# A change to a kernel

A Trainium2 kernel in raw Bass. Each change is traced through the code before it is run; then its result is given, and at the end why.

## The inputs

The reference program's inputs, by name, type and shape:

~~~text
x: float32 [16, 56, 128]
ctx_1024: float32 [16, 1500, 128]
L0_attn_Wqk_t: float32 [128, 128]
L0_attn_Wv_t: float32 [128, 128]
L0_attn_Wo_t: float32 [128, 128]
L0_attn_tau_t: float32 [16, 1, 1]
L0_attn_Wqk_c: float32 [128, 128]
L0_attn_Wv_c: float32 [128, 128]
L0_attn_Wo_c: float32 [128, 128]
L0_attn_tau_c: float32 [8, 1, 1]
L0_attn_ln1_w: float32 [128]
L0_attn_ln1_b: float32 [128]
L0_attn_ln2_w: float32 [128]
L0_attn_ln2_b: float32 [128]
L0_attn_gamma1: float32 [128]
L0_attn_gamma2: float32 [128]
L0_xattn_wq: float32 [128, 128]
L0_xattn_bq: float32 [128]
L0_xattn_wk: float32 [128, 128]
L0_xattn_bk: float32 [128]
L0_xattn_wv: float32 [128, 128]
L0_xattn_bv: float32 [128]
L0_xattn_wo: float32 [128, 128]
L0_xattn_bo: float32 [128]
L0_ffn_gate_w: float32 [8, 128]
L0_ffn_wg: float32 [8, 512, 128]
L0_ffn_wu: float32 [8, 512, 128]
L0_ffn_wd: float32 [8, 128, 512]
~~~

## The kernel

This version passes the check below. Parts that the changes do not touch are left out, as marked.

~~~python
from contextlib import ExitStack
import numpy as np
import concourse.bass as bass
from concourse import mybir
F32 = mybir.dt.float32
F32R = mybir.dt.float32r
ALU = mybir.AluOpType
ACT = mybir.ActivationFunctionType
AX = mybir.AxisListType
B, N, D, S = 16, 56, 128, 1500
H, DH = 16, 8
CH, CD = 8, 16
E, I = 8, 512
EPS = 1e-5
PAIRS = B // 2
PITCH = 64
HQ = H * N
HALF = HQ // 2
KT, KR = 12, S // 12
KC = 3
KW = S // KC
QT7 = HQ // 128
IT = I // 128
GH = 4
GROUPS = H // GH
SHIFT_ROW = 3 * GH * DH
# ... lines 27 to 33 stand in the diff
DUMP = BLANK + EXTRA * TILE
SLOTS = DUMP + 2 * PAIRS * 2 * (PITCH - N)
WIDTH = D + 2
U32 = mybir.dt.uint32
# ... lines 38 to 43 left out
        self.engine, self.sem, self.n = engine, sem, 0
    def mark(self, instruction):
        instruction.then_inc(self.sem, 1)
        self.n += 1
# ... lines 48 to 52 left out
def shape_constants():
    row = np.arange(128)
    ident = np.eye(128)
    head = (row[:, None] // DH == np.arange(H)[None, :]) * 1.0
    den = (row[:, None] == 32 * (row[None, :] // 32) + 16) * 1.0
    quarter = (row[:, None] // DH % 4 == np.arange(4)[None, :]) * 1.0
    block = np.where(row[:, None] % BLOCK // CD == np.arange(BLOCK)[None, :] // CD, 0.0, OFF_BLOCK)
    before = np.broadcast_to((np.arange(E)[None, :] < np.arange(E)[:, None]) * 1.0, (128, E, E)).reshape(128, -1)
    valid = (row[:, None] % PITCH < N) * 1.0
    lower = (row[:, None] < row[None, :]) * 1.0
    ids = np.concatenate([128 * PAIRS * k + row[:, None] * PAIRS + np.arange(PAIRS)[None, :] for k in range(2)], axis=1)
# ... lines 64 to 72 stand in the diff
        lots.append(a.astype(np.float32))
        n += a.shape[1]
    return np.concatenate(lots, axis=1), at
def build(nc, x_in, ctx_in, mats_in, rows_in, cols_in, gate_in, consts_in, const_at, wgu_in, wd_in, slots_in, out):
    ctx = ExitStack()
    with ctx:
        def sb(name, shape, dt=F32):
            return ctx.enter_context(nc.sbuf_tensor(name, shape, dt))
        def sem(name):
            return ctx.enter_context(nc.semaphore(name))
        PS = ctx.enter_context(nc.psum_tensor("PS", [128, 8, 512], F32))
        slots = nc.dram_tensor("slots", (SLOTS, WIDTH), F32, kind="Internal").ap()
        parts = nc.dram_tensor("parts", (2 * 128 * PAIRS + SLOTS, D), F32, kind="Internal").ap()
        X = sb("X", [128, PAIRS, D])
        mats = sb("mats", [128, len(MATS) - S1_MATS, D])
        rows = sb("rows", [128, len(ROWS), D])
        cols = sb("cols", [128, len(COLS)])
        gate = sb("gate", [128, E])
        consts = sb("consts", [128, consts_in.shape[1]])
# ... lines 92 to 94 left out
        C = {n: consts[:, a:a + w] for n, (a, w) in const_at.items()}
# ... lines 96 to 107 left out
        dve_steps = sem("dve_steps")
# ... lines 109 to 131 left out
        def layernorm(dve, step, number, src, dst, ready):
            take_moments(step, src)
            dve.wait_ge(rstd_ready, number + 1)
            normed(dst, src, rstd, ready)
        def power(pool, number, dst, factor, added, pairs=slice(0, PAIRS)):
            nc.gpsimd.tensor_scalar(dst[:, pairs], moments[:, pairs, 1], factor, added, ALU.mult, ALU.add
                                    ).then_inc(eps_added, 1)
            pool.wait_ge(eps_added, number + 2)
            nc.gpsimd.tensor_tensor(dst[:, pairs], dst[:, pairs], minus_half[:, pairs], ALU.pow).then_inc(rstd_ready, 1)
        def layernorm_power(pool, number, pairs=slice(0, PAIRS)):
            pool.wait_ge(moments_ready, number)
# ... lines 143 to 161 left out
        stack_loaded = [sem("stack_loaded_0"), sem("stack_loaded_1")]
        k_projected = sem("k_projected")
# ... lines 164 to 169 left out
        STACK_DMAS = 3 * GROUPS
# ... lines 171 to 177 left out
        def project_keys(pe, b, j, u, c, bank=MISC):
            if c == 0:
                pe.wait_ge(ctx_loaded[j], 16 * (u + 1))
            nc.tensor.matmul(bank[:, 0:KW], MAT["wk"], ctxT[:, j, KW * c:KW * c + KW], start=True, stop=True
                             ).then_inc(k_projected, 1)
# ... lines 183 to 190 left out
        def read_keys(act, b, j, u, c, bank=MISC):
            if later(b, 1):
                act.wait_ge(k_lo_ready, KC * (b - 1) + c + 1)
            act.wait_ge(k_projected, KC * b + c + 1)
            k = slice(KW * c, KW * c + KW)
            if c == 0 and later(b, 2):
                act.wait_ge(stack_loaded[j], 16 * STACK_DMAS * u)
                act.wait_ge(max_scored, QT7 * KC * (b - 1))
            nc.scalar.activation(k_hi[:, j, k], bank[:, 0:KW], ACT.Identity, bias=COL["bk"]).then_inc(k_hi_ready, 1)
            nc.scalar.activation(k_full[:, k], bank[:, 0:KW], ACT.Identity, bias=COL["bk"]).then_inc(k_ready, 1)
        def split_keys(pool, b, j, u):
            if later(b, 2):
                pool.wait_ge(stack_loaded[j], 16 * STACK_DMAS * u)
            for c in range(KC):
                pool.wait_ge(k_ready, KC * b + c + 1)
# ... lines 206 to 208 left out
        def read_values(dve, b, j, c, bank=MISC):
            dve.wait_ge(v_projected, KC * b + c + 1)
            if c == 0 and later(b, 2):
                dve.wait_ge(pv_done, KT * (b - 1))
            nc.vector.tensor_tensor(
# ... lines 214 to 216 left out
                .broadcast_to([KR, 4, H // 2, 2 * DH]), ALU.add).then_inc(v_ready, 1)
# ... lines 218 to 220 left out
        def sb1(name, shape, dt=F32):
            return s1.enter_context(nc.sbuf_tensor(name, shape, dt))
        with s1:
# ... lines 224 to 301 left out
            with nc.Block() as block:
# ... lines 303 to 365 left out
                def _(act):
# ... lines 367 to 369 left out
                    for c in range(2):
                        act.wait_ge(y_turned, c + 1)
                        nc.scalar.activation(T[:, c * 512:(c + 1) * 512], PS[:, c, :], ACT.Identity,
                                             bias=COL["ln1_b"], scale=COL["ln1_w"]).then_inc(y_copied, 1)
                    for c in range(2):
                        act.wait_ge(qk_projected, c + 1)
                        nc.scalar.copy(qkT[:, c * 512:(c + 1) * 512], PS[:, 6 + c, :]).then_inc(qk_read, 1)
# ... lines 377 to 387 left out
                    for k in range(4):
                        last = nc.scalar.activation(wo_quarter[:, k, :], wo_scaled[:, 0, :], ACT.Copy,
                                                    scale=C["quarter"][:, k:k + 1])
# ... lines 391 to 409 left out
                    def copy_tokens(c):
                        act.wait_ge(y_turned, c + 3)
                        once = PS[:, c, :].rearrange("p (b n) -> p b n", n=PITCH).unsqueeze(2)
                        nc.scalar.activation(T2[:, 8 * c:8 * c + 8, :, :], once.broadcast_to([128, B // 2, 2, PITCH]),
                                             ACT.Identity, bias=COL["ln2_b"], scale=COL["ln2_w"]).then_inc(y_copied, 1)
# ... lines 415 to 426 left out
                    def copy_values(c):
                        act.wait_ge(vc_projected, c + 1)
                        nc.scalar.copy(qkT[:, c * 512:(c + 1) * 512], PS[:, 6, :]).then_inc(vc_ready, 1)
                    def exp_gram(c):
                        act.wait_ge(gram_shift, c + 1)
                        part = attn[:, 8 * c:8 * c + 8, :]
                        nc.scalar.activation(part, part, ACT.Exp, scale=-1.0).then_inc(gram_exp, 1)
# ... lines 434 to 455 left out
                def _(dve):
# ... lines 457 to 471 left out
                    def scale_tokens(c):
                        part = slice(c * 512, (c + 1) * 512)
# ... lines 474 to 498 left out
                    def normalise(p, j):
                        dve.wait_ge(exp_ready, p + 1)
                        tile = by_head(probs[:, p % PROBS, :])
                        nc.vector.tensor_reduce(out=row_sum[:, j, :], in_=tile, axis=AX.X, op=ALU.add).then_inc(sum_done, 1)
# ... lines 503 to 533 left out
                    def norm_tokens(number, pairs):
                        dve.wait_ge(rstd_ready, number + 1)
# ... lines 536 to 560 left out
                    def shift_gram(c):
                        part, least = attn[:, 8 * c:8 * c + 8, :], gmin[:, 8 * c:8 * c + 8]
# ... lines 563 to 571 left out
                    def weights_of(c):
                        part, total = attn[:, 8 * c:8 * c + 8, :], gsum[:, 8 * c:8 * c + 8]
# ... lines 574 to 604 left out
                def _(pe):
                    def turn_tokens(number, c):
                        pe.wait_ge(y_ready, 2 * number + c + 1)
                        for p in range(4):
                            last = nc.tensor.transpose(PS[:, c, 128 * p:128 * p + 128], Y[:, 4 * c + p, :], C["ident"])
# ... lines 610 to 623 left out
                    def logit_products(p, j):
# ... lines 625 to 629 left out
                        for g in range(GROUPS):
                            r = slice(32 * g, 32 * g + 32)
                            for e in range(2):
                                rows_ = slice(PITCH * e, PITCH * e + PITCH)
                                tokens = slice(128 * p + PITCH * e, 128 * p + PITCH * e + PITCH)
# ... lines 635 to 760 left out
                    project_keys(pe, 0, 0, 0, 2, SPARE)
                    for c in range(2):
                        project_values(pe, 0, 0, 0, c, VALUE_BANKS[c])
                    mix(1)
# ... lines 765 to 782 stand in the diff
        with s2, s3:
            EARLY = 8
            MAX_PLACES = [(2, 0, 2), (0, 0, 0), (1, 2, 0), (1, 0, 0), (0, 1, 0), (1, 0, 1),
                          (1, 0, 0), (1, 0, 0), (1, 0, 0), (2, 1, 1), (0, 0, 1), (0, 1, 1)]
# ... lines 787 to 789 left out
            HALF_TILES = [slice(0, -(-HALF // 128)), slice(-(-HALF // 128), QT7)]
            HALF_ROWS = HALF_TILES[0].stop
            TURNING_BANKS = [4, 5, 7]
            assert sum(map(sum, MAX_PLACES)) == QT7 * KC
# ... lines 794 to 803 left out
            def bank_turns():
                bank_of, uses = {}, 0
                for t in range(KT):
                    first, second, third = max_chunks(t)
# ... lines 808 to 821 left out
            def turn_bank(b, a):
                return bank("turn", a) if later(b, 1) else MISC
# ... lines 824 to 826 left out
            k_stack = sb2("k_stack", [SHIFT_ROW + 1, 2, GROUPS, S], F32R)
# ... lines 828 to 832 left out
            chunk_max = sb2("chunk_max", [128, QT7, KC])
            P = sb2("P", [KR, RING, HQ])
            ones_row = P[:, :, :].rearrange("p a n -> p (a n)")[0:1, 0:S]
            neg_rows = sb2("neg_rows", [HALF_ROWS, 2, 2, 128], F32R)
# ... lines 837 to 843 stand in the diff
                return s3.enter_context(nc.sbuf_tensor(name, shape, dt))
            slot_rows = sb3("slot_rows", [128, 2, PAIRS, WIDTH])
            logit = sb3("logit", [128, PAIRS, E])
            weight = sb3("weight", [128, PAIRS, E])
            rank = sb3("rank", [128, PAIRS, E])
            best = sb3("best", [128, PAIRS])
            beats = sb3("beats", [128, PAIRS, E, E])
            ties = sb3("ties", [128, PAIRS, E, E])
            chosen = sb3("chosen", [128, 2, PAIRS, E])
            either = sb3("either", [128, PAIRS, E])
            so_far = sb3("so_far", [128, PAIRS, E])
            spots = sb3("spots", [128, 2, PAIRS, E])
            shares = sb3("shares", [128, 2, PAIRS, E])
            share = sb3("share", [128, 2, PAIRS])
            share_sum = sb3("share_sum", [128, PAIRS])
            spot = sb3("spot", [128, 2, PAIRS])
            slot_index = sb3("slot_index", [128, 2, PAIRS], U32)
            count = sb3("count", [128, E])
            more = sb3("more", [128, E])
            more_before = sb3("more_before", [128, E, E])
            begin = sb3("begin", [128, E])
            end = sb3("end", [128, E])
            base = sb3("base", [128, E])
            inside = sb3("inside", [128, EXTRA, E])
            below = sb3("below", [128, EXTRA, E])
# ... lines 869 to 885 stand in the diff
            routed = sem("routed")
            logits_read = sem("logits_read")
            route_shifted = sem("route_shifted")
            route_exp = sem("route_exp")
# ... lines 890 to 893 left out
            slots_ready = sem("slots_ready")
            placed = sem("placed")
            table_ready = sem("table_ready")
# ... lines 897 to 899 left out
            tokens_loaded = [sem(f"tokens_loaded_{i}") for i in range(ROWS_RING)]
            tokens_turned = sem("tokens_turned")
            tokens_copied = sem("tokens_copied")
            gate_done = sem("gate_done")
            gated_ready = sem("gated_ready")
            up_done = sem("up_done")
            hidden_ready = sem("hidden_ready")
            down_done = sem("down_done")
            results_ready = sem("results_ready")
            moved = [sem(f"moved_{i}") for i in range(ROWS_RING)]
# ... lines 910 to 937 left out
            s_done = sem("s_done")
# ... lines 939 to 944 left out
            x2_ready = sem("x2_ready")
# ... lines 946 to 955 left out
            with nc.Block() as block:
                @block.sync
                def _(sp):
                    def load_stack(b, j):
                        if isinstance(b, int) and b < 2:
                            sp.wait_ge(k_lo_ready, KC * (b + 1))
                        else:
                            sp.wait_ge(s_done, KT * (b - 1))
                        for q, part in enumerate((k_hi, k_lo, k_hi)):
                            for g in range(GROUPS):
                                sp.dma_start(k_stack[32 * q:32 * q + 32, j, g, :].bitcast(F32),
                                             part[32 * g:32 * g + 32, j, :].bitcast(F32)).then_inc(stack_loaded[j], 16)
# ... lines 968 to 980 left out
                    load_copies(slice(0, 2), first_copies_loaded)
                    sp.wait_ge(ones_ready, 1)
                    sp.dma_start(k_stack[SHIFT_ROW:SHIFT_ROW + 1, :, :, :].rearrange("p j g k -> p (j g) k").bitcast(F32),
                                 ones_row.unsqueeze(1).broadcast_to([1, 2 * GROUPS, S])).then_inc(ones_loaded, 16)
                    for a in range(2):
                        load_shift(0, 0, a)
                    sp.wait_ge(v_projected, KC)
                    load_ctx(sp, 2, 0)
                    sp.wait_ge(q_rest, 1)
                    load_copies(slice(2, B), copies_loaded)
                    def period(b, j, u):
                        if exists(b + 1, B):
                            load_stack(b + 1, 1 - j)
                            load_shift(b + 1, 1 - j, 0)
                        if exists(b + 3, B):
                            sp.wait_ge(v_projected, KC * (b + 2))
# ... lines 997 to 1032 stand in the diff
                        for k in range(2):
                            sp.dma_start(both_parts[:, k, pairs, :], by_rank[:, k, pairs, :]).then_inc(parts_loaded[h], 16)
                    for h, pairs in enumerate(halves):
                        sp.wait_ge(summed, h + 1)
# ... lines 1037 to 1039 left out
                def _(pool):
                    layernorm_power(pool, 4, slice(0, 1))
# ... lines 1042 to 1046 left out
                    layernorm_power(pool, 5, slice(1, PAIRS))
# ... lines 1048 to 1053 left out
                    def blocks(b, j):
                        q = q_hi[:, :].bitcast(F32).rearrange("p (b n) -> p b n", n=PITCH)[:, bass.ds(b, 1), 0:N]
# ... lines 1056 to 1059 left out
                    def stack_queries(b, j):
                        lay = [SHIFT_ROW, GROUPS, GH, N]
# ... lines 1062 to 1066 left out
                    def split_context(b, j, u):
                        pool.wait_ge(ctx_loaded[j], 16 * (u + 1))
                        if later(b, 3):
                            pool.wait_ge(k_projected, KC * b)
# ... lines 1071 to 1082 left out
                    pool.wait_ge(first_copies_loaded, 16 * STACK_DMAS)
# ... lines 1084 to 1086 left out
                    def period(b, j, u):
                        if exists(b + 1, B):
                            if later(b, 1):
                                pool.wait_ge(s_done, KT * b)
                            stack_queries(b + 1, 1 - j)
                        if exists(b + 2, B):
                            pool.wait_ge(max_scored, QT7 * KC * (b + 1))
# ... lines 1094 to 1097 left out
                        if isinstance(b, int) and b == 0:
                            pool.wait_ge(copies_loaded, 16 * STACK_DMAS)
                    split_context(2, 0, 1)
                    pipelined(pool, period, B)
                    def place_rows(c, pairs):
                        for p in pairs:
                            for k in range(2):
                                nc.gpsimd.indirect_dma_start(
                                    slots, bass.IndirectOffsetOnAxis(ap=slot_index[:, k, p:p + 1], axis=0),
                                    slot_rows[:, k, p, :], None).then_inc(placed, 16)
                    layernorm_power(pool, 6, slice(0, PAIRS - 1))
                    pool.wait_ge(y3_ready, 2)
                    pool.wait_ge(s_done, KT * (B - 1))
# ... lines 1111 to 1114 left out
                    pool.wait_ge(pv_done, KT * B)
                    pool.wait_ge(slots_ready, 1)
                    place_rows(0, range(0, 3))
                    layernorm_power(pool, 7, slice(PAIRS - 1, PAIRS))
                    place_rows(0, range(3, PAIRS - 1))
                    pool.wait_ge(rows_doubled, 2)
# ... lines 1121 to 1131 stand in the diff
                        act.wait_ge(y2_turned, c + 1)
                        nc.scalar.copy(dst, src).then_inc(y2_copied, 1)
                    nc.scalar.copy(wk_hi[:, :], MAT["wk"]).then_inc(wk_split, 1)
                    read_keys(act, 1, 1, 0, 0, FIRST_KEY_BANKS[0])
                    copy_y2(0, T[:, 0:2 * PITCH], PS[:, 1, 0:2 * PITCH])
                    for c in range(1, KC):
                        read_keys(act, 1, 1, 0, c, FIRST_KEY_BANKS[c])
                    act.wait_ge(shift_negated, 2)
                    for p in range(1, PAIRS):
                        last = nc.scalar.activation(Y2[:, p, :], X[:, p, :], ACT.Identity, bias=mean_shift[:, p:p + 1],
                                                    scale=rstd[:, p:p + 1])
                        if p in (3, PAIRS - 1):
                            last.then_inc(y2_rest, 1)
                    for c, part in enumerate(REST):
                        copy_y2(c + 1, T[:, part], PS[:, 6:8, :].rearrange("p a n -> p (a n)")[:, part])
                    for c, part in enumerate(REST):
                        act.wait_ge(q_projected, c + 2)
                        nc.scalar.activation(q_all[:, part], PS[:, 0:2, :].rearrange("p a n -> p (a n)")[:, part],
                                             ACT.Identity, bias=bq_scaled[:, :], scale=DH ** -0.5).then_inc(q_scaled, 1)
                        act.wait_ge(q_scaled, c + 1)
                        nc.scalar.copy(q_hi[:, part], q_all[:, part]).then_inc(q_rounded, 1)
# ... lines 1153 to 1158 left out
                    def exps(b, t):
                        act.wait_ge(s_done, KT * b + t + 1)
                        if later(b, 1) or t >= RING:
                            act.wait_ge(pv_done, KT * b + t - RING + 1)
                        nc.scalar.activation(P[:, t % RING, :].rearrange("p (a n) -> p a n", a=2),
                                             PS[0:KR, 2 * (t % 2):2 * (t % 2) + 2, 0:HALF], ACT.Exp).then_inc(p_ready, 1)
                    def copy_sums(b):
                        act.wait_ge(pv_done, KT * (b + 1))
                        act.wait_ge(o_scaled, b + 1)
                        nc.scalar.copy(heads_sum[:, :], OSUM).then_inc(o_copied, 1)
# ... lines 1169 to 1174 left out
                    def period(b, j, u):
                        for t in range(KT):
                            exps(b, t)
                            if isinstance(b, int) and b == B - 1 and t == 6:
                                exp_weights(0)
                            if exists(b + 2, B) and t in KEY_SLOTS:
                                c = KEY_SLOTS.index(t)
                                read_keys(act, b + 2, j, u + 1, c, bank("key", c))
                            if exists(b + 1, B) and t in TURN_SLOTS:
                                negate_rows(b + 1, 1 - j, u if j == 0 else u + 1, TURN_SLOTS.index(t))
# ... lines 1185 to 1213 stand in the diff
                    step = steps_of["dve"].again(dve)
                    step.mark(take_stats(X, range(1)))
                    step.wait()
                    join_stats(range(1))
# ... lines 1218 to 1224 left out
                    first = slice(0, 2 * PITCH)
                    dve.wait_ge(q_projected, 1)
                    step.mark(nc.vector.tensor_scalar(q_all[:, first], PS[:, 0, first], COL["bq"], DH ** -0.5,
                                                      ALU.add, ALU.mult))
                    step.wait()
                    step.mark(nc.vector.tensor_copy(q_hi[:, first], q_all[:, first]))
                    step.wait()
                    for a in range(2):
                        heads = slice(H // 2 * a, H // 2 * a + H // 2)
                        lay = [128, H // 2, N]
# ... lines 1235 to 1240 left out
                    def take_max(b, j, n):
                        dve.wait_ge(max_scored, QT7 * KC * b + n + 1)
# ... lines 1243 to 1245 left out
                    def join_max(b, a):
                        tiles = HALF_TILES[a]
                        dve.wait_ge(max_taken, QT7 * KC * b + tiles.stop * KC)
                        if later(b, 1):
                            dve.wait_ge(max_turned, 2 * b)
                        nc.vector.tensor_reduce(out=max_turn[:, a, 0:tiles.stop - tiles.start], in_=chunk_max[:, tiles, :],
                                                axis=AX.X, op=ALU.max).then_inc(max_ready, 1)
# ... lines 1253 to 1270 left out
                    def residual(u):
                        dve.wait_ge(out_done, u + 1)
                        nc.vector.tensor_tensor(X[:, bass.ds(u, 1), :], X[:, bass.ds(u, 1), :],
                                                OUT2.unsqueeze(1), ALU.add).then_inc(x2_ready, 1)
# ... lines 1275 to 1288 left out
                    def route(c):
# ... lines 1290 to 1315 left out
                            step.mark(nc.vector.tensor_scalar(so_far[:, 0, :], C["expert"], REGION / 128, None, ALU.mult))
# ... lines 1317 to 1351 left out
                        nc.vector.tensor_tensor(slot_index[:, :, pairs], spot[:, :, pairs],
                                                C["pads"].rearrange("p (k a) -> p k a", k=2)[:, :, pairs], ALU.add
                                                ).then_inc(slots_ready, 1)
                    def plan_extras():
                        region = C["expert"]
                        step.mark(nc.vector.scalar_tensor_tensor(count[:, :], region, -float(REGION), count[:, :], ALU.mult, ALU.add))
                        step.wait()
                        step.mark(nc.vector.tensor_scalar(more[:, :], count[:, :], float(TILE), None, ALU.is_gt))
                        for m in range(2, REGION // TILE):
                            step.wait()
                            step.mark(nc.vector.scalar_tensor_tensor(more[:, :], count[:, :], float(m * TILE), more[:, :],
                                                                     ALU.is_gt, ALU.add))
                        step.wait()
                        before = C["before"].rearrange("p (e f) -> p e f", e=E)
                        step.mark(nc.vector.tensor_tensor(more_before[:, :, :], before, more[:, :].unsqueeze(1).broadcast_to([128, E, E]),
                                                          ALU.mult))
                        step.wait()
                        step.mark(nc.vector.tensor_reduce(out=begin[:, :], in_=more_before[:, :, :], axis=AX.X, op=ALU.add))
                        step.wait()
                        nc.vector.tensor_tensor(end[:, :], begin[:, :], more[:, :], ALU.add)
                        step.mark(nc.vector.tensor_scalar(base[:, :], region, float(REGION), float(TILE - BLANK), ALU.mult, ALU.add))
# ... lines 1373 to 1379 stand in the diff
                        step.mark(nc.vector.tensor_tensor(inside[:, :, :], inside[:, :, :], below[:, :, :], ALU.mult))
                        step.wait()
                        nc.vector.tensor_tensor(below[:, :, :], inside[:, :, :], region.unsqueeze(1).broadcast_to(lay), ALU.mult)
                        step.mark(nc.vector.tensor_tensor(place[:, :, :], inside[:, :, :], base[:, :].unsqueeze(1).broadcast_to(lay), ALU.mult))
                        step.wait()
                        nc.vector.tensor_reduce(out=number[:, 0, :], in_=below[:, :, :], axis=AX.X, op=ALU.add)
# ... lines 1386 to 1392 stand in the diff
                    def last_period(t):
                        if t == 1:
                            copy_turned(0)
                            copy_turned(1)
                            ids = C["ids"].rearrange("p (k a) -> p k a", k=2)
                            nc.vector.tensor_copy(slot_rows[:, :, :, D + 1].bitcast(U32), ids)
# ... lines 1399 to 1402 left out
                    take_chunks(0, 0, range(QT7 * KC))
                    take_chunks(1, 1, range(AHEAD))
                    def period(b, j, u):
                        for t in range(KT):
                            first, second, third = max_chunks(t)
                            mb, mj = max_batch(b, j, t)
                            if exists(mb, B):
                                take_chunks(mb, mj, first)
# ... lines 1411 to 1423 left out
                            if isinstance(b, int) and b == B - 2 and t == OUT_SLOT:
                                dve.wait_ge(x2_ready, PAIRS - 1)
# ... lines 1426 to 1429 left out
                            if isinstance(b, int) and b == B - 1:
# ... lines 1431 to 1436 left out
                    dve.wait_ge(x2_ready, PAIRS)
                    norm_stats(range(PAIRS - 1, PAIRS))
                    dve.wait_ge(rstd_ready, 8)
# ... lines 1440 to 1466 stand in the diff
                        for k in range(2):
                            last = nc.vector.tensor_tensor(X[:, pairs, :], X[:, pairs, :], both_parts[:, k, pairs, :], ALU.add)
                            if k == 0:
# ... lines 1470 to 1473 left out
                def _(pe):
                    pe.wait_ge(v_ready, KC)
# ... lines 1476 to 1480 left out
                    nc.tensor.transpose(PS[:, 1, 0:2 * PITCH], Y2[:, 0, :], C["ident"]).then_inc(y2_turned, 1)
# ... lines 1482 to 1484 left out
                    pe.wait_ge(k_ready, KC + 1)
                    first_key(2)
                    def turn_rest():
                        pe.wait_ge(k_ready, 2 * KC)
# ... lines 1489 to 1504 left out
                    def max_scores(b, j, n):
# ... lines 1506 to 1510 left out
                        if n < KC:
                            pe.wait_ge(k_hi_ready, KC * b + n + 1)
# ... lines 1513 to 1522 left out
                    def turn_max(b, a):
# ... lines 1524 to 1528 left out
                        nc.tensor.transpose(turn_bank(b, a)[:, 0:128], max_turn[:, a, :], C["ident"]).then_inc(max_turned, 1)
                    def scores(b, j, u, t):
                        if t == 0:
                            pe.wait_ge(stack_loaded[j], 16 * STACK_DMAS * (u + 1))
                            pe.wait_ge(q_stacked, b + 1)
                            pe.wait_ge(shift_loaded[j], 16 * QT7 * (u + 1))
                        if later(b, 1) or t >= 2:
                            pe.wait_ge(p_ready, KT * b + t - 1)
                        if t == KT - 1 and exists(b + 2, B):
                            pe.wait_ge(k_lo_ready, KC * (b + 3))
# ... lines 1539 to 1544 left out
                        last.then_inc(s_done, 1)
                    def weigh(b, j, t):
                        pe.wait_ge(p_ready, KT * b + t + 1)
                        if t == 0:
                            if later(b, 1):
                                pe.wait_ge(den_inverted, 2 * b)
                            pe.wait_ge(v_ready, KC * (b + 1))
# ... lines 1552 to 1594 left out
                            last = nc.tensor.transpose(PS[:, NORM_BANKS[g], 128 * i:128 * i + 128], slot_rows[:, 0, p, 0:D], C["ident"])
# ... lines 1596 to 1620 left out
                    def period(b, j, u):
# ... lines 1622 to 1624 left out
                        for t in range(KT):
                            first, second, third = max_chunks(t)
# ... lines 1627 to 1631 left out
                            if exists(b + 2, B) and t in KEY_SLOTS:
# ... lines 1633 to 1637 left out
                                three_passes(bank("key", c)[:, 0:KW], wk_hi[:, :], wk_lo[:, :], ctx_hi[:, k], ctx_lo[:, k]
                                             ).then_inc(k_projected, 1)
# ... lines 1640 to 1653 left out
                            if t in WEIGH_SLOTS:
                                q = WEIGH_SLOTS.index(t) - 1
                                for w in range(QUAD):
                                    if q >= 0:
                                        weigh(b, j, QUAD * q + w)
                                    elif later(b, 1):
                                        weigh(b - 1, 1 - j, KT - QUAD + w)
# ... lines 1661 to 1663 left out
                            if isinstance(b, int) and b == B - 1:
                                last_period(t)
                    pipelined(pe, period, B)
                    for w in range(QUAD):
                        weigh(B - 1, 1, KT - QUAD + w)
# ... lines 1669 to 1671 left out
                    route_logits(1)
                    count_tokens(1)
                    def turn_tokens(n):
                        r = n % ROWS_RING
# ... lines 1676 to 1707 stand in the diff
                        if n + 1 < TILES:
                            turn_tokens(n + 1)
                        gate_or_up(n, 1, hidden_ready, up_done)
                    down(TILES - 1)
def lay_out(a):
    a = {k: np.asarray(v) for k, v in a.items()}
    f = np.float32
    x = np.zeros((128, PAIRS, D), f)
# ... lines 1716 to 1718 left out
    wo = np.zeros((2, 2, 4, 32, D), f)
# ... lines 1720 to 1724 left out
    mats = np.ascontiguousarray(np.stack(mats, axis=1))
    rows = np.stack([a["L0_attn_gamma1"], a["L0_attn_gamma2"], a["L0_xattn_bv"], a["L0_xattn_bo"]])
    rows = np.ascontiguousarray(np.broadcast_to(rows, (128, 4, D)))
    cols = np.stack([a["L0_attn_ln1_w"], a["L0_attn_ln1_b"], a["L0_attn_ln2_w"], a["L0_attn_ln2_b"],
# ... lines 1729 to 1732 left out
    slots = np.zeros((SLOTS, WIDTH), f)
# ... lines 1734 to 1749 left out
    return np.ascontiguousarray(np.stack(halves, axis=0).transpose(2, 0, 1, 3)).reshape(B, N, D)
~~~

## The check

Each version is built for the chip and then run in the instruction-level simulator with its race detector on. The run must end, and the outputs must be finite and agree with the reference within bounds. A version can fail by a data race, a semaphore race, a deadlock, NaN or inf, wrong values, a read of memory that it has not written, or a refusal by the build. The simulator fills memory that was never written with NaN and refuses most reads of bytes that still belong to an earlier tile.

## Change 1, to the kernel above

~~~diff
--- before.py
+++ after.py
@@ -27,7 +27,7 @@
 BLOCK = 32
 BLOCKS = D // BLOCK
 OFF_BLOCK = 1e30
-TILE = 256
+TILE = 128
 EXTRA = (2 * B * N - 1) // TILE
 REGION = -(-B * N // TILE) * TILE
 BLANK = E * REGION
@@ -64,9 +64,10 @@
     spare = np.where(row % PITCH < N, 0, DUMP + 2 * PAIRS * (row // PITCH * (PITCH - N) + row % PITCH - N))
     pads = np.where(valid > 0, 0, spare[:, None] + np.arange(2 * PAIRS)[None, :])
     expert = np.broadcast_to(np.arange(E)[None, :], (128, E))
+    turn = np.broadcast_to(np.arange(EXTRA)[None, :], (128, EXTRA))
     parts = {"ident": ident, "den": den, "block": block,
              "ones": np.ones((128, 128)), "head": head, "quarter": quarter, "before": before, "valid": valid, "lower": lower,
-             "ids": ids, "pads": pads, "expert": expert}
+             "ids": ids, "pads": pads, "expert": expert, "turn": turn}
     at, lots, n = {}, [], 0
     for name, a in parts.items():
         at[name] = (n, a.shape[1])
@@ -765,18 +766,8 @@
                     pe.wait_ge(k_ready, 2)
                     project_values(pe, 0, 0, 0, 2, VALUE_BANKS[2])
                     project_mixed(1)
-        with ExitStack() as until_experts:
-            ctx_hi = until_experts.enter_context(nc.sbuf_tensor("ctx_hi", [128, S], F32R))
-            ctx_lo = until_experts.enter_context(nc.sbuf_tensor("ctx_lo", [128, S], F32R))
-        w_gate_up = sb("w_gate_up", [128, 2, 2 * I])
-        w_down = sb("w_down", [128, 2, IT, D])
-        gate_up_loaded = [sem(f"gate_up_loaded_{j}") for j in range(3)]
-        down_loaded = [sem(f"down_loaded_{j}") for j in range(3)]
-        def load_expert(sp, e, j, gate_up, down):
-            sp.dma_start(gate_up, wgu_in[bass.ds(e, 1), :, :].rearrange("a p n -> p (a n)")
-                         ).then_inc(gate_up_loaded[j], 16)
-            sp.dma_start(down, wd_in[bass.ds(e, 1), :, :, :].rearrange("a p t n -> p (a t) n")
-                         ).then_inc(down_loaded[j], 16)
+        ctx_hi = sb("ctx_hi", [128, S], F32R)
+        ctx_lo = sb("ctx_lo", [128, S], F32R)
         s2, s3 = ExitStack(), ExitStack()
         def sb2(name, shape, dt=F32):
             return s2.enter_context(nc.sbuf_tensor(name, shape, dt))
@@ -837,7 +828,7 @@
             heads_sum = sb2("heads_sum", [128, 4 * N])
             heads_inverse = sb2("heads_inverse", [128, 4 * N])
             heads_out2 = sb2("heads_out2", [128, 4, 2, PITCH])
-            TILES, ROWS_RING = E + EXTRA, 4
+            TILES, ROWS_RING, COPIES = E + EXTRA, 8, 3
             HP = PAIRS // 2
             s2.close()
             def sb3(name, shape, dt=F32):
@@ -869,17 +860,24 @@
             place = sb3("place", [128, EXTRA, E])
             number = sb3("number", [128, 2, EXTRA])
             table = sb3("table", [128, 2, EXTRA], U32)
-            more_gate_up = sb3("more_gate_up", [128, 2 * I])
-            more_down = sb3("more_down", [128, IT, D])
-            tokens = sb3("tokens", [128, ROWS_RING, 2, WIDTH])
+            experts = sb3("experts", [128, E, 3 * I])
+            copied_experts = sb3("copied_experts", [128, COPIES, 3 * I])
+            tokens = sb3("tokens", [128, ROWS_RING, WIDTH])
             tokensT = sb3("tokensT", [128, 2, TILE])
             gated = sb3("gated", [128, 2, IT, TILE])
             hidden = sb3("hidden", [128, 2, IT, TILE])
-            results = sb3("results", [128, 2, 2, D])
+            results = sb3("results", [128, 2, D])
             both_parts = sb3("both_parts", [128, 2, PAIRS, D])
             T3 = ctxT[:, 0, 0:PAIRS * 128]
-            GATE_UP = [w_gate_up[:, 0, :], w_gate_up[:, 1, :], more_gate_up[:, :]]
-            DOWN = [w_down[:, 0, :, :], w_down[:, 1, :, :], more_down[:, :, :]]
+            def expert_of(n):
+                return experts[:, n, :] if n < E else copied_experts[:, n % COPIES, :]
+            experts_loaded = [sem(f"experts_loaded_{e}") for e in range(E)]
+            gate_up_copied = sem("gate_up_copied")
+            down_copied = sem("down_copied")
+            def load_expert(sp, e):
+                sp.dma_start(experts[:, e, 0:2 * I], wgu_in[e]).then_inc(experts_loaded[e], 16)
+                sp.dma_start(experts[:, e, 2 * I:3 * I].rearrange("p (t n) -> p t n", t=IT), wd_in[e]
+                             ).then_inc(experts_loaded[e], 16)
             y3_ready = sem("y3_ready")
             y3_turned = sem("y3_turned")
             y3_copied = sem("y3_copied")
@@ -997,36 +995,28 @@
                             load_ctx(sp, b + 3, 1 - j)
                         if exists(b + 1, B):
                             load_shift(b + 1, 1 - j, 1)
-                        if isinstance(b, int) and b == B - 3:
-                            sp.wait_ge(k_projected, KC * B)
-                            for e in range(2):
-                                load_expert(sp, e, e, GATE_UP[e], DOWN[e])
                     pipelined(sp, period, B)
-                    sp.wait_ge(x2_ready, PAIRS)
-                    load_expert(sp, 2, 2, GATE_UP[2], DOWN[2])
+                    sp.wait_ge(s_done, KT * (B - 1))
+                    sp.wait_ge(stack_loaded[1], 16 * STACK_DMAS * PAIRS)
+                    for e in range(2):
+                        load_expert(sp, e)
+                    sp.wait_ge(s_done, KT * B)
+                    for e in range(2, E):
+                        load_expert(sp, e)
                     def load_tokens(n, first):
                         r = n % ROWS_RING
                         if n >= ROWS_RING:
-                            sp.wait_ge(moved[r], 32 * (n // ROWS_RING))
-                        sp.dma_start(tokens[:, r, :, :], slots[bass.ds(first, TILE), :].rearrange("(a p) c -> p a c", p=128)
-                                     ).then_inc(tokens_loaded[r], 16)
-                    def load_weights(n, e):
-                        sp.wait_ge(down_done, 2 * (n - 2))
-                        load_expert(sp, e, n % 3, GATE_UP[n % 3], DOWN[n % 3])
+                            sp.wait_ge(moved[r], 16 * (n // ROWS_RING))
+                        sp.dma_start(tokens[:, r, :], slots[bass.ds(first, TILE), :]).then_inc(tokens_loaded[r], 16)
                     sp.wait_ge(placed, 16 * 2 * PAIRS)
-                    for n in range(ROWS_RING - 1):
-                        load_tokens(n, n * REGION)
-                    for n in range(3, E):
-                        load_weights(n, n)
+                    for n in range(E):
                         load_tokens(n, n * REGION)
                     sp.wait_ge(table_ready, 1)
                     for x in range(EXTRA):
-                        e = sp.value_load(table[0:1, 0, x:x + 1], min_val=0, max_val=E - 1)
                         first = sp.value_load(table[0:1, 1, x:x + 1], min_val=0, max_val=BLANK + x * TILE)
-                        load_weights(E + x, e)
                         load_tokens(E + x, first)
                     for r in range(ROWS_RING):
-                        sp.wait_ge(moved[r], 32 * len(range(r, TILES, ROWS_RING)))
+                        sp.wait_ge(moved[r], 16 * len(range(r, TILES, ROWS_RING)))
                     halves = [slice(0, HP), slice(HP, PAIRS)]
                     by_rank = parts[0:2 * 128 * PAIRS, :].rearrange("(k p a) d -> p k a d", k=2, a=PAIRS)
                     for h, pairs in enumerate(halves):
@@ -1121,11 +1111,10 @@
                     pool.wait_ge(slots_ready, 2)
                     place_rows(1, range(PAIRS - 1, PAIRS))
                     for n in range(TILES):
-                        pool.wait_ge(results_ready, 2 * (n + 1))
-                        for a in range(2):
-                            row = tokens[:, n % ROWS_RING, a, D + 1:D + 2].bitcast(U32)
-                            nc.gpsimd.indirect_dma_start(parts, bass.IndirectOffsetOnAxis(ap=row, axis=0),
-                                                         results[:, n % 2, a, :], None).then_inc(moved[n % ROWS_RING], 16)
+                        pool.wait_ge(results_ready, n + 1)
+                        row = tokens[:, n % ROWS_RING, D + 1:D + 2].bitcast(U32)
+                        nc.gpsimd.indirect_dma_start(parts, bass.IndirectOffsetOnAxis(ap=row, axis=0), results[:, n % 2, :], None
+                                                     ).then_inc(moved[n % ROWS_RING], 16)
                 @block.scalar
                 def _(act):
                     def copy_y2(c, dst, src):
@@ -1185,29 +1174,39 @@
                             if t == SUMS_SLOT and later(b, 1):
                                 copy_sums(b - 1)
                     pipelined(act, period, B)
-                    def silu(n, q):
-                        act.wait_ge(gate_done, 2 * n + q + 1)
+                    def silu(n):
+                        act.wait_ge(gate_done, n + 1)
                         if n >= 2:
-                            act.wait_ge(hidden_ready, 2 * (n - 2) + q + 1)
-                        nc.scalar.activation(gated[:, n % 2, 2 * q:2 * q + 2, :], PS[:, q, :].rearrange("p (t n) -> p t n", t=2),
+                            act.wait_ge(hidden_ready, n - 1)
+                        nc.scalar.activation(gated[:, n % 2, :, :], PS[:, n % 2, :].rearrange("p (t n) -> p t n", t=IT),
                                              ACT.Silu).then_inc(gated_ready, 1)
                     def weigh_results(n):
-                        act.wait_ge(down_done, 2 * n + 2)
+                        act.wait_ge(down_done, n + 1)
                         if n >= 2:
-                            act.wait_ge(moved[(n - 2) % ROWS_RING], 32 * ((n - 2) // ROWS_RING + 1))
-                        for a in range(2):
-                            nc.scalar.activation(results[:, n % 2, a, :], PS[:, 6 + n % 2, D * a:D * a + D], ACT.Copy,
-                                                 scale=tokens[:, n % ROWS_RING, a, D:D + 1]).then_inc(results_ready, 1)
+                            act.wait_ge(moved[(n - 2) % ROWS_RING], 16 * ((n - 2) // ROWS_RING + 1))
+                        nc.scalar.activation(results[:, n % 2, :], PS[:, 6 + n % 2, 0:D], ACT.Copy,
+                                             scale=tokens[:, n % ROWS_RING, D:D + 1]).then_inc(results_ready, 1)
+                    def copy_gate_up(n, e):
+                        act.wait_ge(up_done, n - COPIES + 1)
+                        for side in range(2):
+                            part = slice(I * side, I * side + I)
+                            nc.scalar.copy(copied_experts[:, n % COPIES, part].unsqueeze(1), experts[:, bass.ds(e, 1), part]
+                                           ).then_inc(gate_up_copied, 1)
                     copy_sums(B - 1)
                     act.wait_ge(y3_ready, 3)
                     nc.scalar.copy(slot_rows[:, 1, PAIRS - 1, 0:D], slot_rows[:, 0, PAIRS - 1, 0:D]).then_inc(rows_doubled, 1)
                     exp_weights(1)
                     nc.scalar.activation(gated[:, 1, 0, 0:1], C["ones"][:, 0:1], ACT.Silu)
+                    act.wait_ge(table_ready, 1)
+                    numbers = [act.value_load(table[0:1, 0, x:x + 1], min_val=0, max_val=E - 1) for x in range(EXTRA)]
+                    for e in range(E):
+                        act.wait_ge(experts_loaded[e], 32)
                     for n in range(TILES):
-                        for q in range(2):
-                            silu(n, q)
+                        silu(n)
                         if n >= 1:
                             weigh_results(n - 1)
+                        if E <= n + 2 < TILES:
+                            copy_gate_up(n + 2, numbers[n + 2 - E])
                     weigh_results(TILES - 1)
                 @block.vector
                 def _(dve):
@@ -1373,7 +1372,7 @@
                         step.wait()
                         step.mark(nc.vector.scalar_tensor_tensor(base[:, :], begin[:, :], -float(TILE), base[:, :], ALU.mult, ALU.add))
                         lay = [128, EXTRA, E]
-                        turn = C["expert"][:, 0:EXTRA].unsqueeze(2).broadcast_to(lay)
+                        turn = C["turn"].unsqueeze(2).broadcast_to(lay)
                         nc.vector.tensor_tensor(inside[:, :, :], turn, begin[:, :].unsqueeze(1).broadcast_to(lay), ALU.is_ge)
                         step.mark(nc.vector.tensor_tensor(below[:, :, :], turn, end[:, :].unsqueeze(1).broadcast_to(lay), ALU.is_lt))
                         step.wait()
@@ -1386,7 +1385,7 @@
                         step.mark(nc.vector.tensor_reduce(out=number[:, 1, :], in_=place[:, :, :], axis=AX.X, op=ALU.add))
                         step.wait()
                         nc.vector.tensor_scalar(table[:, 0, :], number[:, 0, :], 0.0, None, ALU.add)
-                        step.mark(nc.vector.scalar_tensor_tensor(number[:, 1, :], C["expert"][:, 0:EXTRA], float(TILE), number[:, 1, :],
+                        step.mark(nc.vector.scalar_tensor_tensor(number[:, 1, :], C["turn"], float(TILE), number[:, 1, :],
                                                                  ALU.mult, ALU.add))
                         step.wait()
                         nc.vector.tensor_scalar(table[:, 1, :], number[:, 1, :], float(BLANK), None, ALU.add).then_inc(table_ready, 1)
@@ -1440,27 +1439,36 @@
                     norm_pairs(2)
                     copy_turned(2)
                     route(1)
+                    plan_extras()
                     def copy_tokens(n):
                         dve.wait_ge(tokens_turned, n + 1)
                         if n >= 2:
-                            dve.wait_ge(up_done, 2 * (n - 1))
+                            dve.wait_ge(up_done, n - 1)
                         nc.vector.tensor_copy(tokensT[:, n % 2, :], PS[:, 4 + n % 2, 0:TILE]).then_inc(tokens_copied, 1)
-                    def multiply(n, q):
-                        dve.wait_ge(gated_ready, 2 * n + q + 1)
-                        dve.wait_ge(up_done, 2 * n + q + 1)
+                    def multiply(n):
+                        dve.wait_ge(gated_ready, n + 1)
+                        dve.wait_ge(up_done, n + 1)
                         if n >= 2:
-                            dve.wait_ge(down_done, 2 * (n - 1))
-                        nc.vector.tensor_tensor(hidden[:, n % 2, 2 * q:2 * q + 2, :], gated[:, n % 2, 2 * q:2 * q + 2, :],
-                                                PS[:, 2 + q, :].rearrange("p (t n) -> p t n", t=2), ALU.mult
+                            dve.wait_ge(down_done, n - 1)
+                        nc.vector.tensor_tensor(hidden[:, n % 2, :, :], gated[:, n % 2, :, :],
+                                                PS[:, 2 + n % 2, :].rearrange("p (t n) -> p t n", t=IT), ALU.mult
                                                 ).then_inc(hidden_ready, 1)
+                    def copy_down(n, e):
+                        dve.wait_ge(down_done, n - COPIES + 1)
+                        part = slice(2 * I, 3 * I)
+                        nc.vector.tensor_copy(copied_experts[:, n % COPIES, part].unsqueeze(1), experts[:, bass.ds(e, 1), part]
+                                              ).then_inc(down_copied, 1)
+                    dve.wait_ge(table_ready, 1)
+                    numbers = [dve.value_load(table[0:1, 0, x:x + 1], min_val=0, max_val=E - 1) for x in range(EXTRA)]
+                    for e in range(E):
+                        dve.wait_ge(experts_loaded[e], 32)
                     copy_tokens(0)
                     for n in range(TILES):
                         if n + 1 < TILES:
                             copy_tokens(n + 1)
-                        for q in range(2):
-                            multiply(n, q)
-                        if n == 1:
-                            plan_extras()
+                        multiply(n)
+                        if E <= n + 1 < TILES:
+                            copy_down(n + 1, numbers[n + 1 - E])
                     for h in range(2):
                         dve.wait_ge(parts_loaded[h], 32)
                         pairs = slice(HP * h, HP * h + HP)
@@ -1676,32 +1684,32 @@
                         pe.wait_ge(tokens_loaded[r], 16 * (n // ROWS_RING + 1))
                         if n >= 2:
                             pe.wait_ge(tokens_copied, n - 1)
-                        for a in range(2):
-                            last = nc.tensor.transpose(PS[:, 4 + n % 2, 128 * a:128 * a + 128], tokens[:, r, a, 0:D], C["ident"])
-                        last.then_inc(tokens_turned, 1)
+                        nc.tensor.transpose(PS[:, 4 + n % 2, 0:TILE], tokens[:, r, 0:D], C["ident"]).then_inc(tokens_turned, 1)
                     def gate_or_up(n, side, released, done):
-                        for q in range(2):
-                            if n >= 1:
-                                pe.wait_ge(released, 2 * (n - 1) + q + 1)
-                            for t in range(2 * q, 2 * q + 2):
-                                last = nc.tensor.matmul(PS[:, 2 * side + q, TILE * (t % 2):TILE * (t % 2) + TILE],
-                                                        GATE_UP[n % 3][:, I * side + 128 * t:I * side + 128 * t + 128],
-                                                        tokensT[:, n % 2, :], start=True, stop=True)
-                            last.then_inc(done, 1)
+                        if n >= 2:
+                            pe.wait_ge(released, n - 1)
+                        for t in range(IT):
+                            last = nc.tensor.matmul(PS[:, 2 * side + n % 2, TILE * t:TILE * t + TILE],
+                                                    expert_of(n)[:, I * side + 128 * t:I * side + 128 * t + 128],
+                                                    tokensT[:, n % 2, :], start=True, stop=True)
+                        last.then_inc(done, 1)
                     def down(n):
-                        pe.wait_ge(down_loaded[n % 3], 16 * (n // 3 + 1))
-                        pe.wait_ge(hidden_ready, 2 * (n + 1))
+                        if n >= E:
+                            pe.wait_ge(down_copied, n - E + 1)
+                        pe.wait_ge(hidden_ready, n + 1)
                         if n >= 2:
-                            pe.wait_ge(results_ready, 2 * (n - 1))
-                        for a in range(2):
-                            for t in range(IT):
-                                last = nc.tensor.matmul(PS[:, 6 + n % 2, D * a:D * a + D], hidden[:, n % 2, t, 128 * a:128 * a + 128],
-                                                        DOWN[n % 3][:, t, :], start=(t == 0), stop=(t == IT - 1))
-                            last.then_inc(down_done, 1)
+                            pe.wait_ge(results_ready, n - 1)
+                        for t in range(IT):
+                            last = nc.tensor.matmul(PS[:, 6 + n % 2, 0:D], hidden[:, n % 2, t, :],
+                                                    expert_of(n)[:, 2 * I + D * t:2 * I + D * t + D], start=(t == 0), stop=(t == IT - 1))
+                        last.then_inc(down_done, 1)
                     turn_tokens(0)
                     for n in range(TILES):
                         pe.wait_ge(tokens_copied, n + 1)
-                        pe.wait_ge(gate_up_loaded[n % 3], 16 * (n // 3 + 1))
+                        if n < E:
+                            pe.wait_ge(experts_loaded[n], 32)
+                        else:
+                            pe.wait_ge(gate_up_copied, 2 * (n - E + 1))
                         gate_or_up(n, 0, gated_ready, gate_done)
                         if n >= 1:
                             down(n - 1)
~~~

### Trace

1. Hunks in order.
- `TILE` 256→128, which also moves `EXTRA`, `REGION`, `BLANK`, `DUMP`, `SLOTS`.
- New constant `turn`, 128 by `EXTRA`.
- `ctx_hi`/`ctx_lo` stay allocated. `w_gate_up`, `w_down` and their semaphores go.
- `ROWS_RING` 8, `COPIES` 3.
- `experts`, `copied_experts` and new shapes for `tokens` and `results`, all on s3. `load_expert` is rewritten.
- SP: loads gated by `s_done`, `stack_loaded[1]`; one DMA per token tile.
- Pool: one scatter per tile.
- ACT: one `silu`, one weigh, plus `copy_gate_up` and register loads.
- DVE: `plan_extras` moves ahead of the tiles, and `copy_down` is added.
- PE: gate banks 0/1, up 2/3, turn 4/5, down 6/7, each by n%2.

2. Constants. B*N = 896. `REGION` = 7*128 = 896, `EXTRA` = 1791//128 = 13, `BLANK` = 7168, `DUMP` = 8832, `SLOTS` = 8832+256 = 9088 = 71*128, `TILES` = 21. Can 13 extras be too few? The sum of (count-1)//128 over experts, with counts summing to 1792, is at most 1791//128 = 13. One expert holds at most 896 tokens, so it has at most 6 extras, and `range(2, REGION // TILE)` tests m = 2..6 after the first test. That suffices.

3. Extra address: `base` = 896e+128-7168-128*begin. Adding 128x and `BLANK` gives 896e+128+128(x-begin), the second tile of the region onward. An unused extra gives 7168+128x, exactly its `max_val`. The old `C["expert"][:, 0:EXTRA]` has only 8 columns, fewer than 13. Both uses now read `C["turn"]`, 13 wide, built under that key before `at` is filled. `so_far` uses `REGION / 128` = 7.0, exact.

4. Token ring. `load_tokens(8)` waits `moved[0]` >= 16, and `load_tokens(16)` waits 32. Each tile adds 16 once. PE needs 16*(n//8+1): 16, 32, 48. The transpose and the ACT scale read both precede `results_ready`, and the scatter waits for that before `moved` rises, so the overwrite is ordered. Final waits are 48 for r = 0..4 and 32 for r = 5..7, from len(range(r,21,8)). One DMA per slot is in flight on each semaphore.

5. PSUM. Gate tile n writes bank n%2, four 128-column pieces, 2048 bytes, exactly one bank. Each piece is complete with `start=True`, so clearing neighbours' written-bits harms nothing, since no later matmul adds to them. From n = 2 it waits `gated_ready` >= n-1, meaning silu(n-2) has read the bank. Up waits `hidden_ready` >= n-1 for bank 2+n%2. Transpose waits `tokens_copied` >= n-1. Down waits `results_ready` >= n-1, and is one four-step accumulation in its bank with no other group open there. Reader and writer banks stay apart.

6. SBUF doubles. `tokensT[n%2]`: `up_done` >= n-1 covers gate and up of n-2, as matmuls complete in order. `gated`: `hidden_ready` >= n-1. `hidden`: `down_done` >= n-1. `results`: tile 2 waits `moved[0]` >= 16, tile 10 waits `moved[0]` >= 32 for tile 8, tile 20 waits `moved[2]` >= 48 for tile 18. All match the per-tile increments.

7. Copied experts. Tiles 8, 9, 10 take slots 2, 0, 1, and tile 11 takes slot 2 again. `copy_gate_up(11)` waits `up_done` >= 9, so tiles 0..8 are done and slot 2's gate/up is free. `copy_down(11)` waits `down_done` >= 9, so down(8) is done. PE waits `gate_up_copied` >= 2*(n-7): 2 at n = 8, 26 at n = 20. ACT gives 2 per call in tile order. `down_copied` counts 1..13. Columns 0:1024 belong to ACT and 1024:1536 to DVE, so the writers are disjoint.

8. Does this lock up? In PE trip n the order is gate(n), down(n-1), transpose(n+1), up(n). gate(n) needs the ACT copy from ACT trip n-2, which waits `up_done` n-2, reached in PE trip n-3. down(n-1) needs `copy_down(n-1)`, issued in DVE trip n-2 behind multiply(n-2), whose up ran in PE trip n-2. DVE trip n first waits transpose(n+1), which lies behind down(n-1), satisfied by DVE trips n-1 and n-2. At n = 20 no next transpose exists, and the guards skip it. No cycle appears.

9. Start of phase. ACT and DVE wait for all eight `experts_loaded` at 32. SP issues those loads before its `placed` wait and needs only `s_done`. Two DMAs share each semaphore, but only the full 32 is waited for, which the Trainium skill's DMA page makes sound. `table_ready` comes from DVE after `route(1)`, with no tile-loop wait ahead of it. ACT, DVE and SP each wait for it before `value_load`.

10. Is `count` ready for the earlier `plan_extras`? Its first instruction now directly follows the `slots_ready` one. The write of `count` is in omitted lines. `route` steps through marks and waits, and its last instruction visible writes `slot_index`, not `count`. No printed line shows a missing wait.

11. Overlay of s3 on s2, the largest exposure. Tensors ahead of `experts`: `slot_rows` 8320, logit/weight/rank 768, best 32, beats+ties 4096, chosen 512, either+so_far 512, spots+shares 1024, the share/spot/index group 224, count+more 64, more_before 256, begin/end/base 96, inside/below/place 1248, number+table 208. That totals 17360. Experts 0 and 1 lie at about 17360..29648. `k_stack` is 2*24000 bytes, and its half 1 is batch 15's, read until `s_done` = KT*B. If `k_stack` began at 0, expert 1 would reach half 1 by 5648 bytes. Lines 824 to 826, just before `k_stack`, are left out and may hold tensors that shift it. The split at exactly two experts fits such a shift, since half 0 must end between 29648 and 35792. This cannot be settled from the print.

12. Experts 2..7 end near 66512 and wait `s_done` = KT*B only, while `P` is read until `pv_done`. `P` starts after 48000 bytes of `k_stack`, `chunk_max` and omitted tensors (the stacked queries, likely others), so its start is unseen too. Later s3 tensors are safer: token loads follow `placed`, behind Pool's `pv_done` wait, and the dummy `gated` write follows `copy_sums(B - 1)`, which waits `pv_done`.

13. Legality. Copy operands are [128,1,512] on both sides, SBUF to SBUF. The weight DMAs are 1024 and 4x128 wide on matching sources. Space: s3 is about 107 KiB against an unprinted base, so no total can be formed. ACT and DVE each hold 13 register values; the Trainium skill gives no register limit.

14. Weighing. The tile pipeline, counts, address arithmetic and table width all close. What remains is the expert loads over s2 memory, the riskiest access, held by `sp.wait_ge(s_done, KT * (B - 1))` and `sp.wait_ge(s_done, KT * B)`; a race there would be the first fault, then space. No printed line proves either, so the forecast is a pass with moderate confidence.

Verdict before the run: it passes the check (chance of passing: 69 in 100).

### Result

The version failed with a data race.

~~~text
RaceCondition: Single-core race (core 0)
READ(count) without proper synchronization with prior op WRITE(count) which is DVE instruction #702, but this READ is only synchronized with DVE instructions through #701.
Prior Instruction I-3648 : DVE TensorCopy out=[dt.float32@count_set:[[8, 128], [1, 8]]] in=[dt.float32@PS_set+3592:[[4096, 128], [1, 8]]] 
Current Instruction I-3651 : DVE TensorScalarPtr out=[dt.float32@count_set:[[8, 128], [1, 8]]] in=[dt.float32@consts_set+661:[[682, 128], [1, 8]], -896, dt.float32@count_set:[[8, 128], [1, 8]]] op0=AluOpType.mult reverse0=False op1=AluOpType.add reverse1=False apply_transpose=False is_tensor_scalar_addr=False is_scalar_tensor_tensor=True is_tensor_tensor_scan=False negate_second_output=False  update:S[dve_steps]++1
~~~

## Trying a fix

The message names a same-engine race on `count`: I-3648, a DVE TensorCopy (DVE #702), writes it from PSUM, and I-3651, the first `scalar_tensor_tensor` of `plan_extras()`, reads it while synchronized only through #701. The write likely stands in the omitted part of `route`. The change moved `plan_extras()` from inside the tile loop, after trip 1's semaphore waits, to directly behind `route(1)`, with no wait between. Queue order alone does not complete the copy before the read. A repair must supply a DVE wait covering #702, or an explicit drain on DVE. The `slot_index` write that closes `route` increments `slots_ready`; its second increment comes after the copy in queue order, so waiting for 2 covers it without a new count. Inside `plan_extras`, the printed dependent reads already follow marks and waits.

~~~diff
--- before.py
+++ after.py
@@ -1440,4 +1440,5 @@
                     copy_turned(2)
                     route(1)
+                    dve.wait_ge(slots_ready, 2)
                     plan_extras()
                     def copy_tokens(n):
~~~

The wait for `slots_ready` at 2 puts the completed copy before the read of `count`. Both increments come from DVE instructions already queued, so the wait cannot lock up, and it adds no space or count. The build and the run up to `plan_extras()` got through, which weakens the space doubt. Hidden faults remain possible in the tile pipeline, the copied experts and their overlay on older memory; the printed counts close, so a pass is likely. Chance of passing: 79 in 100.

The patched version failed with a data race.

~~~text
RaceCondition: Single-core race (core 0)
WRITE(gated) without proper synchronization with prior op WRITE(gated) which is Activation instruction #430, but this WRITE is only synchronized with Activation instructions through #429.
Prior Instruction I-2536 : ACT Activation out=[dt.float32@gated_set+512:[[1024, 128], [1, 1]]] in=[dt.float32@consts_set+288:[[682, 128], [1, 1]], 0, 1, 0] func=ActivationFunctionType.Silu 
Current Instruction I-2666 : ACT Activation wait:S[gate_done]>=2 out=[dt.float32@gated_set+512:[[1024, 128], [1, 512]]] in=[dt.float32@PS_set+512:[[4096, 128], [1, 512]], 0, 1, 0] func=ActivationFunctionType.Silu  update:S[gated_ready]++1
~~~

### A second try, on top of the first

The race on `count` no longer shows; the next fault is a write after write on `gated`. I-2536, ACT #430, is the dummy `Silu` on `gated[:, 1, 0, 0:1]`; I-2666 is `silu(1)`, which waits only for `gate_done` >= 2 and is synchronized through #429. Before the change, gate matmuls of tile 1 waited for `gated_ready` from tile 0, so `gate_done` carried ACT's progress past the dummy. The change lets `gate_or_up` wait only from n = 2, and `silu` also guards only from n = 2, so tile 1 has neither. A repair can order the dummy before `silu(1)`. Waiting for `gated_ready` >= 1 does so: `silu(0)` follows the dummy on ACT. Other doubled tiles have no such earlier dummy write in the printed lines; from n = 2 their waits close.

~~~diff
--- before.py
+++ after.py
@@ -1177,4 +1177,6 @@
                     def silu(n):
                         act.wait_ge(gate_done, n + 1)
+                        if n == 1:
+                            act.wait_ge(gated_ready, 1)
                         if n >= 2:
                             act.wait_ge(hidden_ready, n - 1)
~~~

`silu(0)` raises `gated_ready` after the dummy in ACT order, so the wait for 1 completes both before `silu(1)` writes. The only later increments of that semaphore come from ACT behind this wait, so neither a semaphore race nor a lock-up follows, and nothing is added in space. The remaining risk is a fault in later tiles that this one hid, above all the copied experts and the extra addresses; their printed counts close, so a pass is likelier. Chance of passing: 80 in 100.

The patched version passed the check.

The run confirms both waits together; neither was run alone in a passing version, and the patched version was not run on a chip. The patch cures the fault. `silu(1)` can no longer start before `silu(0)` completes, so any overlap of the two is given up; the change otherwise stands. Another place is `gate_or_up`, where a wait for `gated_ready` >= 1 at n = 1 would restore the old order. That the `count` copy stands in `route` was a guess at left-out lines.

## Why change 1 failed

The deciding rule behind the messages: an access on DVE or ACT needs a wait that covers the earlier write, on the same engine too, where an explicit drain also serves. Before the change, `tokens_turned` closed a chain from `slots_ready` through Pool, SP and PE. The second write follows the same rule for write after write.

The Trainium skill's VectorE page measured that one intervening DVE op removes a stale read. The `slot_index` write likely stands between, so harm on a chip is unclear.

The trace in hindsight. Step 10 reached the exact pair and let it go: "No printed line shows a missing wait." It assumed that the steps inside `route` covered `count`. Nothing printed on DVE awaited `slots_ready`, the semaphore that the last instruction of `route` increments. Asking which waits the old call site supplied would have led to `tokens_turned`.

Steps 6 and 12 also passed over `gated`. Step 6 checked the waits from n = 2 on, and step 12 placed the dummy write after `copy_sums(B - 1)`, but neither asked what orders it before `silu(1)`. The second run showed that race once the first was gone.

The doubt of steps 11 and 12 about expert loads over s2 memory did not prove out: the patched version keeps those waits and passed in the simulator. Step 14 was therefore wrong to expect the first fault there. Step 9 is also wrong that SP's expert loads need only `s_done`: `sp.wait_ge(stack_loaded[1], 16 * STACK_DMAS * PAIRS)` stands before them too. The result did not turn on that. The byte sums there recount correctly. Step 13 does not: the s3 tensors as printed add up to 107536 bytes per partition, which is about 105 KiB and not 107 KiB; nothing in the result turned on it.

To carry over. When a block of instructions is moved earlier, list the waits that stood before its old place, on other engines too where they carried the order. Check that every earlier access which the block's reads and writes depend on is still covered by a wait. Do the same when a wait guarded by `n >= 1` becomes `n >= 2`.
